# A change to a kernel

A Trainium2 kernel in raw Bass. Each change is traced through the code before it is run; then its result is given, and at the end why.

## The inputs

From the reference program:

~~~python
kernel_name = 'mk_xattn_seq_d4_seqx_r8_5ddb6a'
~~~

The reference program's inputs, by name, type and shape:

~~~text
x: float32 [16, 128, 256]
ctx_2048: float32 [16, 128, 256]
mask_BxS2_ik0: int32 [16, 128]
mask_1x1xSxS2_fc1: float32 [1, 1, 128, 128]
mask_Bx1xSxS2_ff1: float32 [16, 1, 128, 128]
L0_xattn_Wq: float32 [128, 128]
L0_xattn_Wk: float32 [128, 128]
L0_xattn_Wv: float32 [128, 128]
L0_xattn_Wo: float32 [128, 128]
L0_xattn_ln_q_g: float32 [128]
L0_xattn_ln_q_b: float32 [128]
L0_xattn_ln_kv_g: float32 [128]
L0_xattn_ln_kv_b: float32 [128]
L0_xattn_ffn_ln_g: float32 [128]
L0_xattn_ffn_ln_b: float32 [128]
L0_xattn_W1: float32 [128, 256]
L0_xattn_b1: float32 [256]
L0_xattn_W2: float32 [256, 128]
L0_xattn_b2: float32 [128]
L1_xattn_q_w: float32 [256, 256]
L1_xattn_q_b: float32 [256]
L1_xattn_kv_w: float32 [256, 512]
L1_xattn_kv_b: float32 [512]
L1_xattn_out_w: float32 [256, 256]
L1_xattn_out_b: float32 [256]
L1_xattn_postnorm_w: float32 [256]
L1_xattn_mlp_w1: float32 [256, 1024]
L1_xattn_mlp_b1: float32 [1024]
L1_xattn_mlp_w2: float32 [1024, 256]
L1_xattn_mlp_b2: float32 [256]
L2_xattn_ln1_scale: float32 [256]
L2_xattn_ln1_offset: float32 [256]
L2_xattn_wq1: float32 [256, 2048]
L2_xattn_bq1: float32 [2048]
L2_xattn_wk1: float32 [256, 2048]
L2_xattn_bk1: float32 [2048]
L2_xattn_wv1: float32 [256, 2048]
L2_xattn_bv1: float32 [2048]
L2_xattn_wo1: float32 [2048, 256]
L2_xattn_bo1: float32 [256]
L2_xattn_bias_k1: float32 [1, 1, 16, 128]
L2_xattn_bias_v1: float32 [1, 1, 16, 128]
L2_xattn_ln2_scale: float32 [256]
L2_xattn_ln2_offset: float32 [256]
L2_xattn_wq2: float32 [256, 2048]
L2_xattn_bq2: float32 [2048]
L2_xattn_wk2: float32 [256, 2048]
L2_xattn_bk2: float32 [2048]
L2_xattn_wv2: float32 [256, 2048]
L2_xattn_bv2: float32 [2048]
L2_xattn_wo2: float32 [2048, 256]
L2_xattn_bo2: float32 [256]
L2_xattn_bias_k2: float32 [1, 1, 16, 128]
L2_xattn_bias_v2: float32 [1, 1, 16, 128]
L2_xattn_ln_mlp_scale: float32 [256]
L2_xattn_ln_mlp_offset: float32 [256]
L2_xattn_w_fc1: float32 [256, 1024]
L2_xattn_b_fc1: float32 [1024]
L2_xattn_w_fc2: float32 [1024, 256]
L2_xattn_b_fc2: float32 [256]
L3_xattn_ln1_s: float32 [256]
L3_xattn_ln1_b: float32 [256]
L3_xattn_w_qkv: float32 [256, 768]
L3_xattn_b_qkv: float32 [768]
L3_xattn_w_ao: float32 [256, 256]
L3_xattn_b_ao: float32 [256]
L3_xattn_ln2_s: float32 [256]
L3_xattn_ln2_b: float32 [256]
L3_xattn_w_q: float32 [256, 256]
L3_xattn_b_q: float32 [256]
L3_xattn_w_kv: float32 [256, 512]
L3_xattn_b_kv: float32 [512]
L3_xattn_w_co: float32 [256, 256]
L3_xattn_b_co: float32 [256]
L3_xattn_ln3_s: float32 [256]
L3_xattn_ln3_b: float32 [256]
L3_xattn_w1: float32 [256, 1024]
L3_xattn_b1: float32 [1024]
L3_xattn_w2: float32 [1024, 256]
L3_xattn_b2: float32 [256]
~~~

## The kernel

This version passes the check below. Parts that the changes do not touch are left out, as marked.

~~~python
from contextlib import ExitStack
import numpy as np
import concourse.bass as bass
from concourse import mybir
F32 = mybir.dt.float32
BF16 = mybir.dt.bfloat16
I32 = mybir.dt.int32
ALU = mybir.AluOpType
ACT = mybir.ActivationFunctionType
AX = mybir.AxisListType.X
P = 128
B = 16
D = 256
S = 128
H = 16
BANK = 512
# ... lines 17 to 31 left out
COL_AT = {}
# ... lines 33 to 36 left out
ROW_LEN = {n: (S if n.startswith("l0") else D) for n in ROWS}
ROW_AT = {n: sum(ROW_LEN[m] for m in ROWS[:i]) for i, n in enumerate(ROWS)}
N_ROWS = sum(ROW_LEN.values())
class Bank:
    def __init__(self, ap, full, free, jobs):
        self.ap, self.full, self.free, self.jobs = ap, full, free, jobs
    def nth(self, step, job):
        return step * self.jobs + job + 1
class Step:
# ... lines 46 to 48 left out
    def times(self, count, more):
        return self.n * count + more
# ... lines 51 to 73 left out
def load_constants(c, l1_loaded):
    nc = c.nc
    loaded, made, shapes_loaded = (c.lasting(n) for n in ("constants_loaded", "constants_made", "shapes_loaded"))
    with nc.Block() as block:
        @block.sync
        def _(sync):
            sync.dma_start(c.shapes[:, :], c.dram["shapes"]).then_inc(shapes_loaded, 16)
            sync.dma_start(c.cols[:, :], c.dram["cols"]).then_inc(loaded, 16)
            sync.dma_start(c.rows[:, :], c.dram["rows"].rearrange("(a n) -> a n", a=1).to_broadcast([P, N_ROWS]))\
                .then_inc(loaded, 16)
            mine = [n for n in WEIGHTS_01 if n.startswith("l0")]
# ... lines 85 to 92 left out
        def _(pool):
# ... lines 94 to 106 left out
            pool.tensor_copy(c.select[:, :], c.shapes[:, 2 * H:]).then_inc(made, 1)
            pool.wait_ge(made, 11)
def inverse_root(pool, c, chain, at, value, out, eps, n):
    small = c.epsilons[:, 0 if eps == 1e-5 else 1:1 if eps == 1e-5 else 2].unsqueeze(1).to_broadcast([P, n, 1])
    pool.tensor_tensor(out=out, in0=value, in1=small, op=ALU.add).then_inc(chain, 1)
    pool.wait_ge(chain, at + 1)
    return pool.tensor_tensor(out=out, in0=out, in1=c.minus_half[:, 0:n].unsqueeze(2), op=ALU.pow)
def carry_wait(act, c):
    c.carried = (c.carried + 1) % 8
    act.activation(c.waiter_act[:, c.carried:c.carried + 1], c.minus_half[:, 0:1], ACT.Copy)
def norm_transposed(c, name, gamma, beta, add=False):
    nc = c.nc
    with ExitStack() as ctx:
        def sb(n, shape, dt=F32):
            return ctx.enter_context(nc.sbuf_tensor(f"{name}_{n}", shape, dt))
# ... lines 122 to 190 left out
        def _(act):
            def one(i, p, b):
                if add:
                    act.wait_ge(added[p].free, i + 1)
                    carry_wait(act, c)
                    act.activation(staged[:, p, :, :], c.acc[:, :, b, :], ACT.Copy).then_inc(acc_staged, 1)
                act.wait_ge(turned[p].full, i + 1)
                carry_wait(act, c)
                for t in range(2):
                    last = act.activation(c.nT[:, t, b, :], turned[p].ap[:, t * S:(t + 1) * S], ACT.Identity,
                                          bias=c.col(beta, t), scale=c.col(gamma, t))
                last.then_inc(turned[p].free, 1)
            steps(act, one)
def mlp(c, name, w1, b1, w2, func, width, hidden, finish):
# ... lines 205 to 209 left out
    with ExitStack() as ctx:
        def sb(n, shape, dt=F32):
            return ctx.enter_context(nc.sbuf_tensor(f"{name}_{n}", shape, dt))
# ... lines 213 to 276 left out
        def _(act):
            with act.Fori(0, groups // 2) as i:
                for p in range(2):
                    g = i * 2 + p
                    for f in range(ft):
                        bank = up[f % ups]
                        act.wait_ge(bank.full, bank.nth(g, f // ups))
                        act.activation(hT[:, p, f, :], bank.ap[:, :], func, bias=c.col(b1, f), scale=1.0)\
                            .then_inc(bank.free, 1)
        @block.vector
        def _(dve):
            with dve.Fori(0, groups // 2) as i:
                for p in range(2):
                    g = i * 2 + p
                    if channels:
                        bank = down[p]
                        dve.wait_ge(bank.full, i + 1)
                        dve.scalar_tensor_tensor(out=c.x_flat[:, bass.ds(g * BANK, BANK)], in0=bank.ap[:, :],
                                                 scalar=c.col("l0_b2", 0), in1=c.acc_flat[:, bass.ds(g * BANK, BANK)],
# ... lines 296 to 299 left out
                            b = g * 4 + n
                            dve.wait_ge(bias_added, b + 1)
                            dve.wait_ge(bank.full, g + 1)
                            dve.tensor_tensor(out=c.x[:, b, :], in0=c.x[:, b, :], in1=bank.ap[:, 0:D], op=ALU.add)\
                                .then_inc(bank.free, 1)
class Narrow:
    def __init__(self, name, channel_tiles, queries, keys, head_dim, scale, lag, early_jobs, back_jobs, schedule):
        self.name = name
        self.ct = channel_tiles
        self.nq, self.nk, self.dh = queries, keys, head_dim
        self.scale = scale
        self.qt, self.kt = queries // P, keys // P
        self.heads_a_tile = H // channel_tiles
        self.hq, self.hk = BANK // queries, BANK // keys
        self.score_jobs = self.qt * H // self.hk
        self.turned_jobs = self.kt * H // self.hq
        self.lag = lag
# ... lines 317 to 337 stand in the diff
    masked = z.name.startswith("l3")
    cross = z is LAYER3_CROSS
    with ExitStack() as ctx:
        def sb(n, shape, dt=F32):
            return ctx.enter_context(nc.sbuf_tensor(f"{z.name}_{n}", shape, dt))
        sems = []
        def sem(n):
            sems.append(ctx.enter_context(nc.semaphore(f"{z.name}_{n}")))
            return sems[-1]
        QK = sb("QK", [P, 2, z.ct * (z.nq + z.nk)])
        QT = [QK[:, p, 0:z.ct * z.nq].rearrange("p (t q) -> p t q", t=z.ct) for p in range(2)]
        KT = [QK[:, p, z.ct * z.nq:].rearrange("p (t k) -> p t k", t=z.ct) for p in range(2)]
        q_blocks = sb("q_blocks", [P, 2, H, z.nq])
        V = sb("V", [P, 2, z.kt, H, SLOT])
        neg_max_T = sb("neg_max_T", [P, 2, z.nq], BF16)
        width = z.ct * P
        q_bf = sb("q_bf", [P, z.ct, z.nq], BF16)
        k_blocks = sb("k_blocks", [P, H, z.nk], BF16)
        neg_max = sb("neg_max", [P, z.qt, H])
        neg_max_bf = sb("neg_max_bf", [P, z.qt, P], BF16)
        PT = sb("PT", [P, 3, BANK])
        ctx_den = sb("ctx_den", [P, 4, z.nq])
        rden = sb("rden", [P, z.qt, H, 1])
        ctx_q = sb("ctx_q", [P, z.qt, H, z.dh])
        ctx_T = sb("ctx_T", [P, z.ct, z.nq])
        x_T = sb("x_T", [P, 2, 4 * P])
        if l0:
# ... lines 365 to 367 left out
        if l1:
# ... lines 369 to 371 left out
            mask_row = sb("mask_row", [P, B, z.nk], BF16)
# ... lines 373 to 379 left out
        if l0 or l1:
            r = sb("r", [P, z.qt, width])
            rn = sb("rn", [P, z.qt, width])
            stats_b = sb("stats_b", [P, 2, 6])
            mean_var_b = sb("mean_var_b", [P, 2, 2])
            rstd_b = sb("rstd_b", [P, 2, 1])
        if l1 or cross:
            ctx_in = sb("ctx_in", [P, 2, 2, S])
        if masked:
            mask_in = sb("mask_in", [P, 2, 2, S])
            mask_mul = sb("mask_mul", [P, 2, 2, S])
            mask_add = sb("mask_add", [P, 2, 2, S])
            mask_left = sb("mask_left", [P, S])
            mask_parts = sb("mask_parts", [P, 2, 3, S], BF16)
            s_masked = sb("s_masked", [P, 2, BANK])
            s_biased = sb("s_biased", [P, 2, BANK])
            t_masked = sb("t_masked", [P, 3, BANK])
            t_shifted = sb("t_shifted", [P, 2, BANK])
        banks = [ctx.enter_context(nc.psum_tensor(f"{z.name}_psum{i}", [P, BANK], F32)) for i in range(8)]
# ... lines 399 to 405 stand in the diff
            context = group(6, "context", 1, 1)
            back = group(7, "back", 1, z.back_jobs)
        else:
            shifts = []
            context = [Bank(banks[4 + i], sem(f"context{i}_full"), sem(f"context{i}_free"), 1)
                       for i in range(2 if l0 else 1)]
            back = group(6, "back", 2, z.back_jobs)
        loaded = sem("loaded")
        set_up = sem("set_up")
        x_loaded = [sem(f"x_loaded{p}") for p in range(2)]
        mask_loaded = [sem(f"mask_loaded{p}") for p in range(2)]
        mask_made = sem("mask_made")
        mask_copied = sem("mask_copied")
        x_ready = sem("x_ready")
        stats_done = sem("stats_done")
        var_done = sem("var_done")
        rstd_done = sem("rstd_done")
# ... lines 423 to 425 left out
        ln_done = sem("ln_done")
        res_ready = sem("res_ready")
        blocks_ready = sem("blocks_ready")
        q_blocks_ready = sem("q_blocks_ready")
        s_ready = sem("s_ready")
        max_done = sem("max_done")
        probs_ready = sem("probs_ready")
        rden_done = sem("rden_done")
        stats_b_done = sem("stats_b_done")
        var_b_done = sem("var_b_done")
        rstd_b_part = sem("rstd_b_part")
        rstd_b_done = sem("rstd_b_done")
        rn_done = sem("rn_done")
        ctx.callback(clear_semaphores, nc, sems)
        block = ctx.enter_context(nc.Block())
        lag = z.lag
# ... lines 442 to 463 stand in the diff
        def all_heads(ap):
            return ap.unsqueeze(1).to_broadcast([P, 4, S])
        def out_evacuated(b):
            bk, k = K(OUT)
            return bk.free, bk.nth(b, k) + 1
        @block.sync
        def _(sync):
            for bk in front + turned + shifts + context + back:
                sync.sem_inc(bk.free, 1)
            if l1:
                sync.dma_start(mask_int[:, :], c.dram["mask_T"]).then_inc(loaded, 16)
                sync.dma_start(mask_row_int[:, :, :], c.dram["mask"].rearrange("(a b) s -> a b s", a=1))\
                    .then_inc(loaded, 16)
            if masked and not cross:
                sync.dma_start(mask_in[:, 0, :, :], c.dram["self_mask"].rearrange("w p s -> p w s"))\
                    .then_inc(loaded, 16)
            def load(b, p):
                if l0:
# ... lines 482 to 485 left out
                if l1 or cross:
# ... lines 487 to 491 left out
            if l0 or l1 or cross:
                for p in range(2):
                    load(p, p)
                with sync.Fori(1, B // 2) as i:
                    for p in range(2):
                        before = (i - 1) * 2 + p
                        if l0:
                            bk, k = F(T)
                            sync.wait_ge(bk.full, bk.nth(before, k))
                        else:
                            bk, k = F(V_JOBS[-1])
# ... lines 503 to 507 left out
        def _(pool):
# ... lines 509 to 512 left out
            if l1:
# ... lines 514 to 521 left out
            def make_masks(p, before):
                pool.tensor_tensor(out=mask_mul[:, p, :, :], in0=mask_in[:, p, :, :],
                                   in1=c.quarter[:, :].unsqueeze(2).to_broadcast([P, 2, S]), op=ALU.mult)\
# ... lines 525 to 527 left out
                left, one = mask_left[:, :], c.one[:, :].to_broadcast([P, S])
# ... lines 529 to 539 left out
            if masked and not cross:
                pool.wait_ge(loaded, 16)
                make_masks(0, 0)
            def begin(b, part):
                p = b.k % 2
                if part == 0 and l0:
# ... lines 546 to 548 left out
                if part == 0 and l1:
                    pool.tensor_copy(x_in[:, p, :], c.x[:, b.n, :]).then_inc(x_ready, 1)
                if part == 1 and not l1:
                    pool.wait_ge(var_done, b.n + 1)
                    n = 4 if l0 else 1
                    inverse_root(pool, c, rstd_part, b.n, mean_var[:, 0:n, 1:2], rstd[:, 0:n, :], 1e-5, n)\
                        .then_inc(rstd_done, 1)
                if part == 2 and l0:
# ... lines 557 to 562 left out
            def end(b, _, first):
                p = b.k % 2
                if l0:
                    return
                if not first:
                    bk, k = K(OUT)
                    pool.wait_ge(bk.free, b.times(bk.jobs, k + 2 - 2 * bk.jobs))
                    pool.tensor_tensor(out=c.waiter_pool[:, :], in0=c.one[:, :], in1=c.one[:, :], op=ALU.mult)
                pool.tensor_tensor(out=res[:, p, :], in0=c.x[:, b.n, :], in1=c.row(
                    "l1_out_b" if l1 else "l3_co_b" if cross else "l3_ao_b"), op=ALU.add).then_inc(res_ready, 1)
                if cross:
                    pool.wait_ge(mask_loaded[p], (b.n - p) * 8 + 16)
                    if not first:
                        bk = shifts[-1]
                        pool.wait_ge(bk.free, b.times(bk.jobs, 1 - bk.jobs))
                    make_masks(p, b.times(MASK_OPS, 0))
            def early(b, f):
                p = b.k % 2
# ... lines 581 to 597 stand in the diff
                    pool.wait_ge(bk.free, bk.nth(b.n, k) + 1)
                    p = b.k % 2 if cross else 0
                    pool.tensor_tensor(out=by_head(s_biased[:, j % 2, :]), in0=by_head(s_masked[:, j % 2, :]),
                                       in1=all_heads(mask_add[:, p, 0, :]), op=ALU.add).then_inc(s_ready, 1)
            def tail(b, m):
                if TAIL and m == OUT:
                    pool.wait_ge(var_b_done, b.n + 1)
                    n = z.qt
                    inverse_root(pool, c, rstd_b_part, b.n, mean_var_b[:, 0:n, 1:2], rstd_b[:, 0:n, :],
                                 1e-5 if l0 else 1e-6, n).then_inc(rstd_b_done, 1)
            stages = {"begin": begin, "early": early, "score": score, "tail": tail}
            def one_period(early_step, front_step, back_step):
                stages["end"] = lambda b, n: end(b, n, back_step is None)
                period(stages)(early_step, front_step, back_step)
            pipelined3(pool, B, 2, one_period)
        @block.tensor
        def _(pe):
            pe.wait_ge(set_up, 6 if l1 else 3)
            def early(b, f):
                p = b.k % 2
                bk, k = F(f)
                out = bk.ap
                if f == T:
                    if l1:
                        pe.wait_ge(x_ready, b.n + 1)
                    elif l0:
# ... lines 624 to 627 left out
                    for t in range(4 if l0 else 2):
                        src = x_in[:, p, t, :] if l0 else x_in[:, p, t * P:(t + 1) * P] if l1 else xn[:, t, :]
# ... lines 630 to 632 left out
                tk, t0 = F(T)
                pe.wait_ge(tk.free, tk.nth(b.n, t0) + 1)
                if l1 or cross:
# ... lines 636 to 640 left out
                if l0:
                    if f == K_JOB:
# ... lines 643 to 648 left out
                elif l1:
                    other = ctx_in[:, p, :, :]
                    if f == K_JOB:
                        for m in range(2):
                            for half, src in enumerate((other, own)):
# ... lines 654 to 657 left out
                    elif f == Q_JOB:
# ... lines 659 to 665 left out
                            last = pe.matmul(out[:, 0:D], src[:, t, :], w["l1_wv"][:, t, :],
                                             start=(t == 0), stop=(t == 1))
                else:
                    other = ctx_in[:, p, :, :] if cross else own
                    wq, wk, wv = (w["l3_wqc"], w["l3_wkc"], w["l3_wvc"]) if cross else (w["l3_wq"], w["l3_wk"], w["l3_wv"])
                    if f == K_JOB:
                        for j, (wt, src) in enumerate(((wq, own), (wk, other))):
                            for m in range(2):
                                for t in range(2):
                                    last = pe.matmul(out[:, (2 * j + m) * P:(2 * j + m + 1) * P],
                                                     wt[:, t, m * P:(m + 1) * P], src[:, t, :],
                                                     start=(t == 0), stop=(t == 1))
                    else:
                        for t in range(2):
                            last = pe.matmul(out[:, 0:D], other[:, t, :], wv[:, t, :], start=(t == 0), stop=(t == 1))
                last.then_inc(bk.full, 1)
            def score(b, j):
# ... lines 683 to 689 stand in the diff
                last = pe.matmul(bk.ap[:, :], q_bf[:, t, q * P:(q + 1) * P], k_blocks[:, h:h + z.hk, :],
                                 start=True, stop=not l1)
                if l1:
                    last = pe.matmul(bk.ap[:, :], c.ones_bf[:, :],
                                     mask_row[:, b.n, :].unsqueeze(1).to_broadcast([P, z.hk, z.nk]),
# ... lines 695 to 701 stand in the diff
                    last = pe.transpose(bk.ap[:, :].bitcast(BF16)[:, q * P:(q + 1) * P], neg_max_bf[:, q, :],
                                        c.ident_bf[:, :])
                last.then_inc(bk.full, 1)
# ... lines 705 to 711 stand in the diff
                        pe.wait_ge(bk.free, bk.nth(b.n, k) + 1)
                    pe.wait_ge(q_blocks_ready, b.times(z.ct, z.ct))
                    if masked:
                        pe.wait_ge(mask_made, b.times(MASK_OPS, MASK_OPS) if cross else MASK_OPS)
                if n < z.turned_jobs:
                    chunk, kt = n // z.kt, n % z.kt
                    h = chunk * z.hq
                    t = h // z.heads_a_tile
                    bk, k = turned[n % 2], n // 2
                    pe.wait_ge(bk.free, bk.nth(b.n, k))
                    last = pe.matmul(bk.ap[:, :], KT[p][:, t, kt * P:(kt + 1) * P], q_blocks[:, p, h:h + z.hq, :],
                                     start=True, stop=True)
                    if masked:
                        last.then_inc(bk.full, 1)
                        bk = shifts[n % 2]
                        pe.wait_ge(bk.free, bk.nth(b.n, k))
# ... lines 728 to 731 left out
                    for i in range(z.hq):
                        last = pe.matmul(bk.ap[:, i * z.nq:(i + 1) * z.nq],
                                         c.select16[:, h + i:h + i + 1].to_broadcast([P, P]), neg_max_T[:, p, :],
                                         start=False, stop=True, skip_group_check=True)
                    last.then_inc(bk.full, 1)
                if n >= lag:
                    m = n - lag
                    chunk, kt = m // z.kt, m % z.kt
                    pe.wait_ge(probs_ready, b.times(z.turned_jobs, m + 1))
                    for i in range(z.hq):
                        h = chunk * z.hq + i
                        g, j = h // 4, h % 4
                        cb, at = g * z.nq // BANK, g * z.nq % BANK
                        if kt == 0 and j == 0 and at == 0:
                            pe.wait_ge(context[cb].free, b.n + 1)
                        last = pe.matmul(context[cb].ap[j * SLOT:(j + 1) * SLOT, at:at + z.nq], V[:, p, kt, h, :],
                                         PT[:, m % 3, i * z.nq:(i + 1) * z.nq],
                                         start=(kt == 0), stop=(kt == z.kt - 1))
                    if kt == z.kt - 1 and (h + 1) * z.nq % (4 * BANK) == 0:
                        last.then_inc(context[cb].full, 1)
            def tail(b, m):
                bk, k = K(m)
# ... lines 754 to 762 left out
                elif m == CTX_T:
                    for j in TURN:
                        tb, tk = K(j)
# ... lines 766 to 768 left out
                    for i in range(2):
                        src = flat[:, i, :] if l0 else flat[:, 0, i * P:(i + 1) * P]
                        last = pe.transpose(out[:, i * P:(i + 1) * P], src, c.ident[:, :])
                elif m == OUT:
                    tb, tk = K(CTX_T)
                    pe.wait_ge(tb.free, tb.nth(b.n, tk) + 1)
                    pe.wait_ge(bk.free, bk.nth(b.n, k))
                    wo = c.w["l0_wo" if l0 else "l1_wo" if l1 else "l3_wco" if cross else "l3_wao"]
                    for q in range(z.qt):
                        for t in range(z.ct):
                            last = pe.matmul(out[:, q * width:(q + 1) * width], ctx_T[:, t, q * P:(q + 1) * P],
                                             wo[:, t, :], start=(t == 0), stop=(t == z.ct - 1 and not l0))
                        if l0:
                            last = pe.matmul(out[:, q * P:(q + 1) * P], x_T[:, b.k % 2, q * P:(q + 1) * P],
                                             c.ident[:, :], start=False, stop=True)
                else:
                    src = r
                    if m == TAIL[-1]:
                        pe.wait_ge(rn_done, b.n + 1)
                        src = rn
                    else:
                        ob, ok = K(OUT)
# ... lines 791 to 796 left out
            pipelined3(pe, B, 2, period({"early": early, "score": score, "turn": turn, "stream": stream, "tail": tail}))
        @block.scalar
        def _(act):
            act.wait_ge(set_up, 6 if l1 else 3)
            def early(b, f):
                p = b.k % 2
                bk, k = F(f)
                if f in V_JOBS:
                    return
                act.wait_ge(bk.full, bk.nth(b.n, k))
                if f == T:
                    if masked:
                        g, be = ("l3_ln2_g", "l3_ln2_b") if cross else ("l3_ln1_g", "l3_ln1_b")
                        for t in range(2):
                            last = act.activation(x_T[:, p, t * P:(t + 1) * P], bk.ap[:, t * P:(t + 1) * P], ACT.Identity,
                                                  bias=c.col(be, t), scale=c.col(g, t))
                    else:
# ... lines 814 to 834 stand in the diff
                    act.wait_ge(mask_copied, b.n + 1)
                if masked:
                    act.wait_ge(shifts[n % 2].free, shifts[n % 2].nth(b.n, n // 2) + 1)
                    act.activation(PT[:, n % 3, :], t_shifted[:, n % 2, :], ACT.Exp).then_inc(probs_ready, 1)
                    return
                bk, k = turned[n % 2], n // 2
                act.wait_ge(bk.full, bk.nth(b.n, k))
                bias = mask_step[:, :] if l1 and n % z.kt == 0 else 0.0
                act.activation(PT[:, n % 3, :], bk.ap[:, :], ACT.Exp, bias=bias, scale=z.scale).then_inc(probs_ready, 1)
                act.wait_ge(probs_ready, b.times(z.turned_jobs, n + 1))
                act.sem_inc(bk.free, 1)
            def tail(b, m):
                bk, k = K(m)
                if m in TURN or m == OUT:
                    return
                act.wait_ge(bk.full, bk.nth(b.n, k))
                if m == CTX_T:
                    if l0:
                        last = act.activation(ctx_T[:, 0, :], bk.ap[:, 0:z.nq], ACT.Copy)
                    else:
                        name = "l1_v_b" if l1 else "l3_v_b2" if cross else "l3_v_b1"
                        for t in range(2):
                            last = act.activation(ctx_T[:, t, :], bk.ap[:, t * P:(t + 1) * P], ACT.Identity,
                                                  bias=c.col(name, t), scale=1.0)
                elif l0:
                    carry_wait(act, c)
                    if m == TAIL[-1]:
                        last = act.activation(c.nT_flat[:, bass.ds(b.n * 256, 256)], bk.ap[:, 0:256], ACT.Identity,
                                              bias=c.col("l0_ffn_b", 0), scale=c.col("l0_ffn_g", 0))
                    else:
                        last = act.activation(c.acc_flat[:, bass.ds(b.n * 256, 256)], bk.ap[:, 0:256], ACT.Copy)
                else:
                    carry_wait(act, c)
                    for t in range(2):
                        last = act.activation(c.nT[:, t, b.n, :], bk.ap[:, t * P:(t + 1) * P], ACT.Copy,
                                              scale=c.col("l1_post", t))
                last.then_inc(bk.free, 1)
            pipelined3(act, B, 2, period({"early": early, "stream": stream, "tail": tail}))
        @block.vector
        def _(dve):
            dve.wait_ge(set_up, 6 if l1 else 3)
            def begin(b, part):
                if l1:
                    return
                p = b.k % 2
                tiles = [x_in[:, p, t, :] for t in range(4)] if l0 else [c.x[:, b.n, :]]
                if part == 1:
                    if l0:
                        dve.wait_ge(x_ready, b.n + 1)
                    for t, x in enumerate(tiles):
# ... lines 885 to 891 left out
                if part == 2:
                    dve.wait_ge(rstd_done, b.n + 1)
                    for t, x in enumerate(tiles):
                        out = xn[:, t, :] if l0 else xn[:, 0:2, :].rearrange("p t c -> p (t c)")
# ... lines 896 to 898 left out
            def early(b, f):
# ... lines 900 to 902 left out
                bk, k = F(f)
                dve.wait_ge(bk.full, bk.nth(b.n, k))
                for t in range(2 if l0 else 1):
                    kt = t if l0 else f - V_JOBS[0]
                    src = bk.ap[:, t * width:(t + 1) * width].rearrange("p (h d) -> p h d", h=H)
                    last = dve.tensor_copy(V[:, p, kt, :, 0:z.dh], src)
                last.then_inc(bk.free, 1)
                if f == V_JOBS[0]:
                    bk, k = F(Q_JOB)
                    dve.wait_ge(bk.free, bk.nth(b.n, k) + 1)
                    for t in range(z.ct):
                        heads = slice(t * z.heads_a_tile, (t + 1) * z.heads_a_tile)
                        shape = [P, z.heads_a_tile, z.nq]
                        dve.tensor_tensor(out=q_blocks[:, p, heads, :],
                                          in0=QT[p][:, t, :].unsqueeze(1).to_broadcast(shape),
                                          in1=c.head_mask(z.dh)[:, heads].unsqueeze(2).to_broadcast(shape),
                                          op=ALU.mult).then_inc(q_blocks_ready, 1)
            def maximum(b, j, src):
                per_tile = H // z.hk
# ... lines 922 to 924 left out
            def score(b, j):
                bk, k = F(z.early_jobs + j)
                dve.wait_ge(bk.full, bk.nth(b.n, k))
                if not masked:
# ... lines 929 to 931 left out
                if cross:
                    dve.wait_ge(mask_made, b.times(MASK_OPS, MASK_OPS))
                dve.tensor_tensor(out=by_head(s_masked[:, j % 2, :]), in0=by_head(bk.ap[:, :]),
                                  in1=all_heads(mask_mul[:, p, 0, :]), op=ALU.mult).then_inc(bk.free, 1)
                if j > 0:
                    dve.wait_ge(s_ready, b.times(4, j))
                    maximum(b, j - 1, s_biased[:, (j - 1) % 2, :])
            def parts(b, _):
                if masked:
                    dve.wait_ge(s_ready, b.times(4, 4))
                    maximum(b, 3, s_biased[:, 1, :]).then_inc(max_done, 1)
                    dve.wait_ge(max_done, b.times(3, 1))
                else:
                    for j in (z.score_jobs - 2, z.score_jobs - 1):
                        bk, k = F(z.early_jobs + j)
                        dve.wait_ge(bk.free, bk.nth(b.n, k) + 1)
                    dve.sem_inc(max_done, 1)
                dve.tensor_copy(neg_max_bf[:, :, 0:H], neg_max[:, :, :]).then_inc(max_done, 1)
                dve.wait_ge(max_done, b.times(3, 2))
# ... lines 951 to 957 stand in the diff
                bk, k = shifts[n % 2], n // 2
                dve.wait_ge(bk.full, bk.nth(b.n, k))
                tb = turned[n % 2]
                dve.wait_ge(tb.free, tb.nth(b.n, k) + 1)
                if n >= 2:
                    dve.wait_ge(probs_ready, b.times(4, n - 1))
                dve.tensor_tensor(out=t_shifted[:, n % 2, :], in0=t_masked[:, n % 3, :], in1=bk.ap[:, :],
                                  op=ALU.add).then_inc(bk.free, 1)
            def stream(b, n):
                if masked:
                    if n < z.turned_jobs:
                        p = b.k % 2 if cross else 0
                        bk, k = turned[n % 2], n // 2
                        dve.wait_ge(bk.full, bk.nth(b.n, k))
                        dve.tensor_tensor(out=by_head(t_masked[:, n % 3, :]), in0=by_head(bk.ap[:, :]),
                                          in1=all_heads(mask_mul[:, p, 1, :]), op=ALU.mult).then_inc(bk.free, 1)
                    if 1 <= n <= z.turned_jobs:
                        shift(b, n - 1)
                for i, cb in enumerate(context):
                    if n == (z.turned_jobs * (i + 1)) // len(context) + lag - 1:
                        dve.wait_ge(cb.full, b.n + 1)
                        per = 4 // len(context)
                        dve.tensor_copy(ctx_den[:, i * per:(i + 1) * per, :].rearrange("p g q -> p (g q)"),
                                        cb.ap[:, 0:per * z.nq]).then_inc(cb.free, 1)
            def tail(b, m):
                p = b.k % 2
                bk, k = K(m)
                if m in TURN:
                    q = m - TURN[0]
                    dve.wait_ge(bk.full, bk.nth(b.n, k))
                    slots = bk.ap[:, :].rearrange("p (h s) -> p h s", h=H)
                    dve.reciprocal(rden[:, q, :, :], slots[:, :, z.dh:z.dh + 1]).then_inc(rden_done, 1)
                    dve.wait_ge(rden_done, b.times(z.qt, q + 1))
                    dve.tensor_tensor(out=ctx_q[:, q, :, :], in0=slots[:, :, 0:z.dh],
                                      in1=rden[:, q, :, :].to_broadcast([P, H, z.dh]), op=ALU.mult).then_inc(bk.free, 1)
                elif m == OUT:
                    dve.wait_ge(bk.full, bk.nth(b.n, k))
                    if masked:
# ... lines 996 to 999 left out
                    if l0:
# ... lines 1001 to 1005 left out
                    if l0:
# ... lines 1007 to 1019 left out
                    else:
                        dve.tensor_tensor_reduce(out=rn[:, 0, :], in0=r[:, 0, :], in1=r[:, 0, :], scale=1.0 / D,
# ... lines 1022 to 1026 left out
            pipelined3(dve, B, 2, period({"begin": begin, "early": early, "score": score, "parts": parts, "turn": turn,
                                          "stream": stream, "tail": tail}))
def extra_scores(c, a):
    nc = c.nc
    with ExitStack() as ctx:
        def sb(n, shape, dt=F32):
            return ctx.enter_context(nc.sbuf_tensor(f"l2x{a}_{n}", shape, dt))
# ... lines 1034 to 1037 left out
        W = H * P
        wq = sb("wq", [P, 2, W])
        vectors = sb("vectors", [P, 4, W])
        U = sb("U", [P, 2, H])
        offset = sb("offset", [P, H])
# ... lines 1043 to 1047 left out
        def _(sync):
            sync.dma_start(wq[:, :, :], c.dram[f"l2_wq{a}"].rearrange("(t p) n -> p t n", p=P)).then_inc(loaded, 16)
            sync.dma_start(vectors[:, :, :], c.dram[f"l2_rows{a}"].rearrange("(a v) n -> a v n", a=1)
                           .to_broadcast([P, 4, W])).then_inc(loaded, 16)
        @block.gpsimd
        def _(pool):
# ... lines 1054 to 1056 left out
            for t in range(2):
                pool.tensor_copy(c.acc[:, t, :, :].rearrange("p b s -> p (b s)"),
                                 c.col(f"l2_bo{a}", t).to_broadcast([P, B * S])).then_inc(done, 1)
        @block.vector
        def _(dve):
# ... lines 1062 to 1068 left out
            for t in range(2):
                dve.tensor_reduce(U[:, t, :], wq[:, t, :].rearrange("p (h d) -> p h d", h=H), AX, ALU.add)\
                    .then_inc(summed, 1)
            dve.tensor_reduce(offset[:, :], vectors[:, 0, :].rearrange("p (h d) -> p h d", h=H), AX, ALU.add)\
# ... lines 1073 to 1075 left out
            dve.tensor_tensor(out=c.extra[:, :, :], in0=psum[:, 0:B * H].rearrange("p (b h) -> p h b", h=H),
                              in1=offset[:, :].unsqueeze(2).to_broadcast([P, H, B]), op=ALU.add).then_inc(done, 1)
        @block.tensor
        def _(pe):
            pe.wait_ge(summed, 2)
            for b in range(B):
                for t in range(2):
                    last = pe.matmul(psum[:, b * H:(b + 1) * H], c.nT[:, t, b, :], U[:, t, :],
                                     start=(t == 0), stop=(t == 1))
            last.then_inc(scored, 1)
def wide_heads(c, a):
    nc = c.nc
    G = 4
    T = G * S
    scale = float(P) ** -0.5
    steps = H * G
    with ExitStack() as ctx:
        def sb(n, shape, dt=F32):
            return ctx.enter_context(nc.sbuf_tensor(f"l2h{a}_{n}", shape, dt))
# ... lines 1095 to 1099 left out
        QT = sb("QT", [P, 2, T])
        KT = sb("KT", [P, 2, T])
        q_bf = sb("q_bf", [P, T], BF16)
# ... lines 1103 to 1140 left out
        def _(sync):
# ... lines 1142 to 1148 left out
            with sync.Fori(1, H // 2) as i:
# ... lines 1150 to 1157 left out
        def _(pe):
# ... lines 1159 to 1180 left out
            def scores(s):
                pe.wait_ge(copied, s.times(2, 2))
                pe.wait_ge(s_bank.free, s_bank.nth(s.n, 0))
                for i in range(G):
                    last = pe.matmul(s_bank.ap[:, i * S:(i + 1) * S], q_bf[:, i * S:(i + 1) * S],
                                     k_bf[:, i * S:(i + 1) * S], start=True, stop=True)
                last.then_inc(s_bank.full, 1)
            def turn_shift(s):
                pe.wait_ge(max_done, s.times(OPS, OPS - 2))
# ... lines 1190 to 1192 left out
            def scores_T(s):
# ... lines 1194 to 1196 left out
                for i in range(G):
                    cols = slice(i * S, (i + 1) * S)
                    pe.matmul(t_bank.ap[:, cols], KT[:, p, cols], QT[:, p, cols], start=True, stop=False)
                    last = pe.matmul(t_bank.ap[:, cols], c.select4[:, i:i + 1].to_broadcast([P, P]), shift_T[:, p, :],
# ... lines 1201 to 1227 left out
            def both(fr, bk):
                if bk is not None:
                    scores_T(bk)
                if fr is not None:
                    q_or_k(fr, 0)
                    q_or_k(fr, 1)
                if bk is not None:
                    context(bk)
                if fr is not None:
                    values(fr)
                if bk is not None:
                    turn_context(bk)
                if fr is not None:
                    scores(fr)
                if bk is not None:
                    output(bk, 0)
                    output(bk, 1)
                if fr is not None:
# ... lines 1246 to 1248 left out
        def _(act):
            def vectors(s):
                at = COL_AT[f"l2_bq{a}"][0]
                act.activation(head_vectors[:, (s.k // G) % 2, :, :],
                               c.cols[:, at:at + 4 * H].rearrange("p (v h) -> p v h", v=4)[:, :, bass.ds(head(s), 1)],
                               ACT.Copy).then_inc(vectors_ready, 1)
# ... lines 1255 to 1257 left out
            def q_or_k(s, which):
                bk = (q_bank, k_bank)[which]
                dst = (QT, KT)[which][:, s.k % 2, :]
                act.wait_ge(bk.full, s.n + 1)
                act.activation(dst, bk.ap[:, :], ACT.Identity, bias=vector(s, which),
                               scale=1.0).then_inc(bk.free, 1)
            def probs(s):
                act.wait_ge(t_bank.full, t_bank.nth(s.n, 0))
                act.activation(PT[:, :], t_bank.ap[:, :], ACT.Exp, scale=scale).then_inc(t_bank.free, 1)
            def extra(s):
                act.wait_ge(max_done, s.times(OPS, OPS))
                act.activation(extra_prob[:, s.k % 2, :], extra_arg[:, s.k % 2, :], ACT.Exp, scale=scale)\
                    .then_inc(extra_ready, 1)
            def context(s):
                act.wait_ge(t_bank.full, t_bank.nth(s.n, 1))
                act.activation(ctx_T[:, :], t_bank.ap[:, :], ACT.Identity, bias=vector(s, 3), scale=1.0)\
                    .then_inc(t_bank.free, 1)
            def both(fr, bk):
                if bk is not None:
                    probs(bk)
                if fr is not None:
# ... lines 1279 to 1282 left out
                if bk is not None:
                    context(bk)
                if fr is not None:
# ... lines 1286 to 1288 left out
        def _(dve):
            dve.wait_ge(set_up, 2)
            def copies(s):
                for bk, dst, src in ((q_bank, q_bf, QT), (k_bank, k_bf, KT)):
                    dve.wait_ge(bk.free, s.n + 2)
                    dve.tensor_copy(dst[:, :], src[:, s.k % 2, :]).then_inc(copied, 1)
            def values(s):
                dve.wait_ge(v_bank.full, s.n + 1)
                bias = c.value_bias[:, bass.ds(head(s) * P, P)].unsqueeze(1).to_broadcast([P, G, P])
                dve.tensor_tensor(out=V[:, s.k % 2, :, 0:P], in0=v_bank.ap[:, :].rearrange("p (i d) -> p i d", i=G),
                                  in1=bias, op=ALU.add).then_inc(v_bank.free, 1)
            def maxima(s):
# ... lines 1301 to 1307 left out
                dve.wait_ge(max_done, s.times(OPS, 1))
                dve.tensor_scalar(out=shift[:, 0:G], in0=max_all[:, :], scalar1=-1.0, scalar2=None, op0=ALU.mult)\
                    .then_inc(max_done, 1)
                dve.wait_ge(max_done, s.times(OPS, 2))
# ... lines 1312 to 1315 left out
                dve.wait_ge(max_done, s.times(OPS, 4))
                dve.tensor_tensor(out=extra_arg[:, p, :], in0=extra_arg[:, p, :], in1=shift[:, G:2 * G], op=ALU.add)\
                    .then_inc(max_done, 1)
                dve.wait_ge(max_done, s.times(OPS, 5))
# ... lines 1320 to 1323 left out
            def context(s):
                p = s.k % 2
                dve.wait_ge(extra_ready, s.n + 1)
                for j, bk in enumerate(pv_bank):
                    two = slice(2 * j, 2 * j + 2)
                    pv = bk.ap[:, 0:2 * (P + 1)].rearrange("p (i d) -> p i d", i=2)
                    dve.wait_ge(bk.full, s.n + 1)
                    dve.tensor_tensor(out=den[:, two].unsqueeze(2), in0=extra_prob[:, p, two].unsqueeze(2),
                                      in1=pv[:, :, P:P + 1], op=ALU.add).then_inc(den_done, 1)
                    dve.wait_ge(den_done, s.times(4, 2 * j + 1))
                    dve.reciprocal(rden[:, two], den[:, two]).then_inc(den_done, 1)
                    dve.wait_ge(den_done, s.times(4, 2 * j + 2))
                    dve.tensor_tensor(out=ctx_q[:, two, :], in0=pv[:, :, 0:P],
                                      in1=rden[:, two].unsqueeze(2).to_broadcast([P, 2, P]), op=ALU.mult)\
# ... lines 1338 to 1343 left out
            def both(fr, bk):
                if fr is not None:
                    copies(fr)
                if bk is not None:
                    context(bk)
                if fr is not None:
                    values(fr)
                    maxima(fr)
                if bk is not None:
                    output(bk, 0)
                    output(bk, 1)
                if fr is not None:
                    turned_shift(fr)
            pipelined(dve, steps, 8, both)
def build(nc, dram, out):
    c = Chip()
    c.nc, c.dram, c.out = nc, dram, out
    with ExitStack() as ctx:
        def sb(n, shape, dt=F32):
            return ctx.enter_context(nc.sbuf_tensor(n, shape, dt))
# ... lines 1364 to 1382 left out
        c.shapes = sb("shapes", [P, 2 * H + H + 4])
        c.select = sb("select", [P, H + 4], BF16)
        c.select16 = c.select[:, 0:H]
        c.select4 = c.select[:, H:H + 4]
        def col(name, t):
            at, n = COL_AT[name]
            return c.cols[:, at + t:at + t + 1]
        def row(name):
            return c.rows[:, ROW_AT[name]:ROW_AT[name] + ROW_LEN[name]]
        def pair(name):
            return c.rows[:, ROW_AT[name]:ROW_AT[name] + 2 * S].rearrange("p (s c) -> p s c", s=2).unsqueeze(2)\
                .to_broadcast([P, 2, 2, S])
        def head_mask(dim):
            return c.shapes[:, 0:H] if dim == 8 else c.shapes[:, H:2 * H]
        c.col, c.row, c.pair, c.head_mask = col, row, pair, head_mask
# ... lines 1398 to 1401 left out
        with ExitStack() as early:
            for name in WEIGHTS_01:
                shape = WEIGHTS_01[name]
                c.w[name] = early.enter_context(nc.sbuf_tensor(name, list(shape), F32))
            load_constants(c, l1_loaded)
            with nc.sbuf_tensor("pos", [P, 4, P], F32) as pos:
                c.pos = pos
                load_positions(c)
                narrow_attention(c, LAYER0)
            mlp(c, "l0_mlp", c.w["l0_w1"], "l0_b1", c.w["l0_w2"], ACT.Gelu, P, 2 * P, "channels")
            narrow_attention(c, LAYER1)
            mlp(c, "l1_mlp", c.w["l1_w1"], "l1_b1", c.w["l1_w2"], ACT.Gelu_apprx_tanh, D, FF, "l1_b2")
        with ExitStack() as late:
            for name in WEIGHTS_23:
                c.w[name] = late.enter_context(nc.sbuf_tensor(name, list(WEIGHTS_23[name]), F32))
            with ExitStack() as two:
                c.ctx_T_flat = two.enter_context(nc.sbuf_tensor("ctx_T_all", [P, 2 * B * S], F32))
                c.ctx_T = c.ctx_T_flat[:, :].rearrange("p (t b s) -> p t b s", t=2, b=B)
                c.value_bias = two.enter_context(nc.sbuf_tensor("value_bias", [P, H * P], F32))
                c.extra = two.enter_context(nc.sbuf_tensor("extra", [P, H, B], F32))
# ... lines 1422 to 1428 left out
            narrow_attention(c, LAYER3_SELF)
            narrow_attention(c, LAYER3_CROSS)
# ... lines 1431 to 1468 left out
def laid_out(i):
# ... lines 1470 to 1479 left out
    def tiles(w):
        return w.reshape(-1, P, w.shape[1]).transpose(1, 0, 2)
# ... lines 1482 to 1509 left out
    for n in (1, 2):
# ... lines 1511 to 1516 left out
        by_head = [g[f"L2_xattn_w{v}{n}"].reshape(2, P, H, P).transpose(2, 1, 0, 3).reshape(H, P, D) for v in "qkv"]
        a[f"l2_heads{n}"] = np.stack(by_head + [g[f"L2_xattn_wo{n}"].reshape(H, P, D)], 1)
# ... lines 1519 to 1528 left out
    p, h = np.arange(P)[:, None], np.arange(H)[None, :]
# ... lines 1530 to 1533 left out
def kernel(**inputs):
# ... lines 1535 to 1538 left out
    dram = {k: nc.dram_tensor(f"in_{k}", v.shape, mybir.dt.from_np(v.dtype), kind="ExternalInput").ap()
# ... lines 1540 to 1544 left out
~~~

## The check

Each version is built for the chip and then run in the instruction-level simulator with its race detector on. The run must end, and the outputs must be finite and agree with the reference within bounds. A version can fail by a data race, a semaphore race, a deadlock, NaN or inf, wrong values, a read of memory that it has not written, or a refusal by the build. The simulator fills memory that was never written with NaN and refuses most reads of bytes that still belong to an earlier tile.

## Change 1, to the kernel above

~~~diff
--- before.py
+++ after.py
@@ -317,21 +317,19 @@
         self.early_jobs = early_jobs
         self.back_jobs = back_jobs
         self.schedule = schedule.split()
-LAYER0 = Narrow("l0", 1, 256, 256, 8, 8.0 ** -0.5, 1, 3, 7, """
-    stream0 score0 stream1 score1 begin0 stream2 score2 stream3 score3 begin1 stream4 score4 stream5 score5 begin2
-    stream6 score6 stream7 score7 stream8 score8 stream9 score9 stream10 stream11 stream12 stream13 stream14
-    stream15 stream16
-    tail1 score10 tail2 score11 tail3 score12 score13 tail4 score14 tail5 score15 early0 early1 parts tail6
-    turn early2 end""")
-LAYER1 = Narrow("l1", 2, 128, 256, 16, 1.0 / 16, 1, 5, 5, """
-    stream0 score0 begin0 stream1 score1 begin1 stream2 score2 begin2 stream3 score3 stream4 score4 stream5 stream6
-    stream7 stream8
-    tail1 score5 score6 tail2 score7 early0 early1 tail3 early2 parts tail4 early3 turn early4 end""")
+LAYER0 = Narrow("l0", 1, 256, 256, 8, 8.0 ** -0.5, 1, 3, 6, """
+    tail1 begin0 stream0 begin1 tail2 stream1 tail3 stream2 begin2 stream3 tail4 stream4 early0 tail5
+    stream5 tail6 early1 stream6 early2 stream7 stream8 score0 score1 stream9 score2 score3 stream10 score4 score5
+    stream11 score6 score7 stream12 score8 score9 stream13 score10 score11 stream14 score12 score13
+    stream15 score14 score15 parts stream16 turn end""")
+LAYER1 = Narrow("l1", 2, 128, 256, 16, 1.0 / 16, 1, 5, 4, """
+    tail1 begin0 stream0 tail2 early0 stream1 early1 tail3 stream2 early2 stream3 tail4 early3 early4
+    stream4 score0 stream5 score1 score2 stream6 score3 score4 stream7 score5 score6 score7 parts stream8 turn end""")
 SCHEDULE3 = """
-    stream0 score0 begin0 stream1 score1 begin1 stream2 score2 begin2 stream3 score3 stream4 stream5
-    tail1 early0 tail2 parts early1 tail3 turn early2 end"""
-LAYER3_SELF = Narrow("l3s", 2, 128, 128, 16, 1.0, 2, 3, 4, SCHEDULE3)
-LAYER3_CROSS = Narrow("l3c", 2, 128, 128, 16, 1.0, 2, 3, 4, SCHEDULE3)
+    tail1 begin0 begin1 stream0 begin2 tail2 stream1 early0 tail3 end stream2 early1 early2 stream3
+    score0 stream4 score1 score2 stream5 score3 parts turn"""
+LAYER3_SELF = Narrow("l3s", 2, 128, 128, 16, 1.0, 2, 3, 3, SCHEDULE3)
+LAYER3_CROSS = Narrow("l3c", 2, 128, 128, 16, 1.0, 2, 3, 3, SCHEDULE3)
 def narrow_attention(c, z):
     nc = c.nc
     l0, l1 = z is LAYER0, z is LAYER1
@@ -399,7 +397,7 @@
         def group(at, what, n, jobs):
             return [Bank(banks[at + i], sem(f"{what}{i}_full"), sem(f"{what}{i}_free"), -(-(jobs - i) // n))
                     for i in range(n)]
-        front = group(0, "front", 2, z.early_jobs + z.score_jobs)
+        front = group(0, "front", 2, z.early_jobs + z.score_jobs + 1)
         turned = group(2, "turned", 2, z.turned_jobs)
         if masked:
             shifts = group(4, "shifts", 2, z.turned_jobs)
@@ -442,22 +440,21 @@
         def F(f):
             return front[f % 2], f // 2
         def K(m):
-            return back[m % len(back)], m // len(back)
+            return back[(m - 1) % len(back)], (m - 1) // len(back)
         def period(stages):
-            def run(early_step, front_step, back_step):
-                at = {"begin": early_step, "early": early_step, "end": early_step,
-                      "score": front_step, "parts": front_step, "turn": front_step,
-                      "stream": back_step, "tail": back_step}
+            def run(front_step, middle_step, back_step):
                 for entry in z.schedule:
                     stage = entry.rstrip("0123456789")
-                    if stage in stages and at[stage] is not None:
-                        stages[stage](at[stage], int(entry[len(stage):] or 0))
+                    step = {"stream": middle_step, "tail": back_step}.get(stage, front_step)
+                    if stage in stages and step is not None:
+                        stages[stage](step, int(entry[len(stage):] or 0))
             return run
+        N_JOB = z.early_jobs + z.score_jobs
         T, Q_JOB, K_JOB, V_JOBS = 0, (2 if l1 else 1), (1 if l1 else 1), ([3, 4] if l1 else [2])
         TURN = list(range(1, 1 + z.qt))
         CTX_T = z.qt + 1
         OUT = CTX_T + 1
-        TAIL = list(range(OUT + 1, z.back_jobs))
+        TAIL = list(range(OUT + 1, z.back_jobs + 1))
         MASK_OPS = 6
         def by_head(ap):
             return ap.rearrange("p (h s) -> p h s", h=4)
@@ -581,17 +578,14 @@
                 if f == 0:
                     return
                 if f == V_JOBS[0]:
-                    for job in {Q_JOB, K_JOB}:
-                        bk, k = F(job)
-                        pool.wait_ge(bk.free, bk.nth(b.n, k) + 1)
-                    for t in range(z.ct):
-                        heads = slice(t * z.heads_a_tile, (t + 1) * z.heads_a_tile)
-                        shape = [P, z.heads_a_tile, z.nk]
+                    bk, k = F(K_JOB)
+                    pool.wait_ge(bk.free, bk.nth(b.n, k) + 1)
+                    for h in range(0, H, 4):
+                        heads, shape = slice(h, h + 4), [P, 4, z.nk]
                         pool.tensor_tensor(out=k_blocks[:, heads, :],
-                                           in0=KT[p][:, t, :].unsqueeze(1).to_broadcast(shape),
+                                           in0=KT[p][:, h // z.heads_a_tile, :].unsqueeze(1).to_broadcast(shape),
                                            in1=c.head_mask(z.dh)[:, heads].unsqueeze(2).to_broadcast(shape),
                                            op=ALU.mult).then_inc(blocks_ready, 1)
-                    pool.tensor_copy(q_bf[:, :, :], QT[p]).then_inc(blocks_ready, 1)
             def score(b, j):
                 if masked:
                     bk, k = F(z.early_jobs + j)
@@ -683,7 +677,10 @@
                 per_tile = H // z.hk
                 q, h = j // per_tile, j % per_tile * z.hk
                 if j == 0:
-                    pe.wait_ge(blocks_ready, b.times(1 + z.ct, 1 + z.ct))
+                    qb, qk = F(Q_JOB)
+                    pe.wait_ge(qb.free, qb.nth(b.n, qk) + 1)
+                if q == 0 and h % 4 == 0:
+                    pe.wait_ge(blocks_ready, b.times(4, 1 + h // 4))
                 bk, k = F(z.early_jobs + j)
                 pe.wait_ge(bk.free, bk.nth(b.n, k))
                 t = h // z.heads_a_tile
@@ -695,7 +692,7 @@
                                      start=False, stop=True)
                 last.then_inc(bk.full, 1)
             def turn(b, _):
-                bk, k = K(0)
+                bk, k = F(N_JOB)
                 pe.wait_ge(max_done, b.times(3, 3))
                 pe.wait_ge(bk.free, bk.nth(b.n, k))
                 for q in range(z.qt):
@@ -705,7 +702,7 @@
             def stream(b, n):
                 p = b.k % 2
                 if n == 0:
-                    bk, k = K(0)
+                    bk, k = F(N_JOB)
                     pe.wait_ge(bk.free, bk.nth(b.n, k) + 1)
                     for job in V_JOBS:
                         bk, k = F(job)
@@ -814,21 +811,28 @@
                         n = 4 if l0 else 2
                         last = act.activation(x_T[:, p, 0:n * P], bk.ap[:, 0:n * P], ACT.Copy)
                 elif l0:
+                    act.activation(q_bf[:, 0, :], bk.ap[:, 0:z.nq], ACT.Copy)
                     last = act.activation(QK[:, p, :], bk.ap[:, :], ACT.Copy)
                 elif l1:
                     dst, name = (QT[p], "l1_q_b") if f == Q_JOB else (KT[p], "l1_k_b")
                     n = z.nq if f == Q_JOB else z.nk
                     for t in range(2):
+                        if f == Q_JOB:
+                            act.activation(q_bf[:, t, :], bk.ap[:, t * n:(t + 1) * n], ACT.Identity,
+                                           bias=c.col(name, t), scale=1.0)
                         last = act.activation(dst[:, t, :], bk.ap[:, t * n:(t + 1) * n], ACT.Identity,
                                               bias=c.col(name, t), scale=1.0)
                 else:
-                    for j, (dst, name) in enumerate(((QT[p], "l3_q_b"), (KT[p], "l3_k_b"))):
+                    for j, (dst, name) in enumerate(((KT[p], "l3_k_b"), (QT[p], "l3_q_b"), (q_bf, "l3_q_b"))):
+                        at = 2 * P if j == 0 else 0
                         for t in range(2):
-                            last = act.activation(dst[:, t, :], bk.ap[:, (2 * j + t) * P:(2 * j + t + 1) * P],
+                            last = act.activation(dst[:, t, :], bk.ap[:, at + t * P:at + (t + 1) * P],
                                                   ACT.Identity, bias=c.col(name + ("2" if cross else "1"), t), scale=1.0)
                 last.then_inc(bk.free, 1)
             def stream(b, n):
-                if n >= z.turned_jobs:
+                if masked:
+                    n -= 1
+                if n not in range(z.turned_jobs):
                     return
                 if l1 and n == 0:
                     act.activation(mask_step[:, :], mask_col[:, bass.ds(b.n, 1)], ACT.Copy).then_inc(mask_copied, 1)
@@ -951,7 +955,7 @@
                 dve.tensor_tensor(out=neg_max_bf[:, :, H:2 * H], in0=neg_max[:, :, :], in1=neg_max_bf[:, :, 0:H],
                                   op=ALU.subtract).then_inc(max_done, 1)
             def turn(b, _):
-                bk, k = K(0)
+                bk, k = F(N_JOB)
                 dve.wait_ge(bk.full, bk.nth(b.n, k))
                 dve.tensor_copy(neg_max_T[:, b.k % 2, :], bk.ap[:, :].bitcast(BF16)[:, 0:z.nq]).then_inc(bk.free, 1)
             def shift(b, n):
~~~

### Trace

1. The hunks, in order.
- Hunk 1: new schedules for L0, L1 and both L3 layers; back_jobs goes 7→6, 5→4, 4→3.
- Hunk 2: the front group gets one more job.
- Hunk 3: `K(m)` counts from m-1. `period` now runs begin/early/score/parts/turn/end on the newest step, `stream` one step behind and `tail` two behind. `N_JOB` is new; `TAIL` ends at back_jobs+1.
- Hunk 4: Pool waits only for K_JOB, builds `k_blocks` in four pieces of 4 heads, and drops the `q_bf` copy.
- Hunk 5: PE score waits on Q_JOB's free and on blocks_ready per piece.
- Hunks 6, 7, 9: the `neg_max` transpose moves from back to front bank F(N_JOB).
- Hunk 8: ACT writes `q_bf`; the masked ACT stream is shifted by one.

2. Front counts. L0: score_jobs = 2·16/2 = 16, so 3+16+1 = 20 jobs, 10 per bank; N_JOB = 19, giving front[1], k = 9. L1: 5+8+1 = 14, 7 each; N_JOB = 13, front[1], k = 6. L3: 3+4+1 = 8, 4 each; N_JOB = 7, front[1], k = 3. Every value 0..jobs-1 is used once per step. For L0 at b = 1, T needs front0.free ≥ 11: the initial 1 plus ten evacuations. The counts agree.

3. Back counts. L0: TURN = [1,2], CTX_T = 3, OUT = 4, TAIL = [5,6]; `(m - 1)` puts three jobs on each bank, and group gives 3 and 3. L1: m = 1..4, two per bank, TAIL = [4]. L3: m = 1..3 on one bank with jobs 3, TAIL empty. No job 0 remains, since both turn bodies and PE's stream-0 wait name F(N_JOB).

4. Does the transpose bank get reused too early? PE turn waits `bk.free ≥ bk.nth(b.n, k)`, so L0's score 14 (job 17, k = 8) has been evacuated. DVE waits full, copies the `0:z.nq` BF16 columns PE wrote, and increments free. PE stream0 of that step, a period later, waits nth+1. `neg_max_T` has two parities; the write for b+2 follows PE's turn(b+2), which PE issues after stream(b). The skill page on PSUM says matmuls complete in program order, so that holds.

5. `q_bf` is one buffer, newly written by ACT. Could ACT overwrite it while PE scores step b-1? ACT early(b) waits Q_JOB's full, incremented by a PE matmul issued after every score(b-1); by in-order completion those reads are finished. Read after write: PE at j = 0 waits `qb.nth(b.n, qk) + 1`, incremented by `last`. In L0 the `q_bf` copy precedes `last`, in L1 it precedes each QT write, in L3 it is `last` itself. ScalarE is strict FIFO, so the increment covers it.

6. Values of the copies. L3's PE puts wq at columns 0..255 and wk at 256..511 (`2 * j + m`). ACT uses at = 2P for K and 0 for both Q and `q_bf`, with matching biases. L0's `q_bf` takes columns 0:256, which is QT's part of QK. The shapes [P, ct, nq] fit, and the BF16 output lands in SBUF, so PSUM's write-dtype rule is not touched.

7. `k_blocks` pieces: h = 0, 4, 8, 12, four increments per step. PE at q = 0, h%4 = 0 waits 4b + 1 + h//4: b = 0 gives 1, 2, 3, 4; b = 15 gives 61..64. With hk = 2, heads h and h+1 stay in one piece; with hk = 4 the chunk is one piece. The tile index h//heads_a_tile is right (L1: 0, 0, 1, 1). Later q rows need no wait, since all four have been met. For overwriting, Pool waits K_JOB's free(b), which follows ACT, which follows PE's K matmul(b), which follows score(b-1). In L1 K_JOB = 1 is separate from Q_JOB = 2, and Pool no longer reads Q, so the dropped wait guards nothing.

8. Two-parity buffers. KT, V and q_blocks are written in period b and read by PE stream(b) in period b+1, then rewritten in b+2 behind a PE full that follows. Pool's and DVE's reads of KT and QT are covered because PE waited all blocks_ready and q_blocks_ready. L0's x_T[p] is read by PE OUT (tail4) of b-2 in the very period in which ACT early0(b) rewrites it. Is it ordered? The schedule has `tail4 stream4 early0`; ACT waits T's full, after tail4 on PE. Ordered.

9. Single tail buffers. ctx_den(b) is filled late in one period and read by TURN in the next. DVE's refill needs context full, L0 at stream8 (8+1-1), after tail1 and tail2 on PE. L1 and L3 put tail1 first. ctx_q and ctx_T are refilled only after PE's next tail jobs.

10. PT under the masked shift. ACT stream n does exp(n-1), n = 1..4; n = 0 and 5 return. DVE stream n does shift(n-1), and PE's context m = n-2 waits exp(n-2), from ACT's stream n-1. No wait points forward. PT[0] for exp(3) was read by m = 0 in PE stream2; exp(3) depends on shift(3), which needs PE stream3. t_shifted for the next step's shift(0) follows PE stream0, after stream5 waited all probs.

11. Masks in L3 cross. `end` precedes score0 of the same step, so mask_made reaches 6b+6 first. Pool waits shifts[-1].free ≥ (b-1)·2+1, meaning all shifts through b-2, which ran in the previous period. Both parities of mask_mul, mask_add and mask_parts are then free. res[p] waits OUT free of b-2, and `tail3` stands before `end`. `back_step is None` is still true exactly for b = 0 and 1. The reload wait for mask_in is in omitted lines and cannot be judged.

12. Deadlock across the shared order: Pool early V needs ACT's K_JOB; parts needs the last scores, and in L3 Pool's score3; turn needs parts; begin2 needs begin1; L0 tail6 needs rn from tail4. Each lies earlier or in the same entry. xn is rewritten by begin2(b+1) only after DVE's early V(b), whose full follows PE's transposes.

13. Weighing: no hunk leads to a fault. The riskiest new access is ACT's write of the single `q_bf` beside PE's scores, closed by `act.wait_ge(bk.full, bk.nth(b.n, k))` with PE's in-order completion. Residual doubt sits in omitted waits on x_in, mask_in and the tails. The forecast is a pass.

Verdict before the run: it passes the check (chance of passing: 83 in 100).

### Result

The version passed the check.

## Why change 1 passed

A near version deadlocked:

~~~text
DeadlockException: Deadlock detected!
simulate(): machine quiescent with 24 timeline(s) still parked — deadlock:
  core 0 I-10490: parked on SemWait { wait: SyncWait { sync_type: semaphore, id: 172, ant_name: Some("l3s_front1_free"), wait_mode: sem_ge_imm, wait_value: Some(6), wait_reg: None }, receive_overhead_ns: 35 }
  core 0 I-10709: parked on SemWait { wait: SyncWait { sync_type: semaphore, id: 172, ant_name: Some("l3s_front1_free"), wait_mode: sem_ge_imm, wait_value: Some(6), wait_reg: None }, receive_overhead_ns: 12 }
[cut]
~~~

From that version to this one:

~~~diff
--- before.py
+++ after.py
@@ -831,5 +831,7 @@
                 last.then_inc(bk.free, 1)
             def stream(b, n):
-                if n >= z.turned_jobs:
+                if masked:
+                    n -= 1
+                if n not in range(z.turned_jobs):
                     return
                 if l1 and n == 0:
~~~

The easiest place to break was the cross-engine order in the masked layers. In `SCHEDULE3` the entries run `stream2 early1 early2 stream3`. DVE computes `shift(b, n - 1)` in stream n, and its `early` for job 2 waits on Q_JOB's free, which ACT increments in early1.

Without `n -= 1`, ACT's stream2 does exp 2. That waits for shift 2, which DVE issues only in stream3, behind early2. DVE's early2 waits for ACT's early1, which stands behind ACT's stream2. The cycle closes.

The message fits. With 4 jobs on front bank 1 and k = 0, `bk.nth(b.n, k) + 1` is 4b + 2, so 6 at b = 1, the first step whose period also holds a stream. I-10490 and I-10709 both wait for `l3s_front1_free` ≥ 6. Four printed waits have this semaphore and value: DVE's q_blocks wait, Pool's k_blocks wait and PE's two waits in score 0. The message does not say which two these are.

With `n -= 1`, ACT's stream2 does exp 1 and needs shift 1, which DVE issues in its own stream2, before early2. Exp 2 moves to stream3, after ACT's early1. The deciding rule comes from the code: in this shared schedule no engine may wait on work that another engine issues behind a wait on the first engine's later entries.

On a chip. No chip run of this version is shown, and a pass in the simulator leaves that open.

The trace in hindsight. The forecast was right. Step 10 decided it: ACT stream n does exp(n-1), DVE stream n does shift(n-1), and "No wait points forward." One sentence of step 11 is false: "Both parities of mask_mul, mask_add and mask_parts are then free." The wait covers the shifts through b-2, so only parity p of step b is free; stream(b-1) still reads the other parity of mask_mul in the same period. It did no harm, since `make_masks` is called for parity p alone. Step 12 listed Pool's wait on ACT's K_JOB but not DVE's wait on Q_JOB's free in early2, one of the two waits of the near version's cycle, so the risk was closed without being named. Steps 11 and 12 rested in part on left-out lines: the mask_in reload, `pipelined3`, and L0's writes of `rn`. The pass settles, for this simulator run, the doubts about omitted waits on x_in, mask_in and the tails.

To carry over. When one schedule string orders several engines and a stage runs one entry late on one of them, list for each consumer entry the producer's entry and every wait the producer meets before it, including waits in other stages such as `early`.
